# A change to a kernel

A Trainium2 kernel in raw Bass. Each change is traced through the code before it is run; then its result is given, and at the end why.

## The inputs

From the reference program:

~~~python
kernel_name = 'mk_adj_preln_d4_adj_r2_0abb9e'
~~~

The reference program's inputs, by name, type and shape:

~~~text
x: float32 [2048, 128]
adj: float32 [2048, 2048]
L0_gnn_W: float32 [128, 128]
L0_gnn_b: float32 [128]
L1_gnn_W1: float32 [64, 128]
L1_gnn_W2: float32 [64, 64]
L1_gnn_W3: float32 [64, 128]
L1_gnn_U1: float32 [2, 128, 128]
L1_gnn_U2: float32 [2, 128, 128]
L1_gnn_ln_g: float32 [128]
L1_gnn_ln_b: float32 [128]
L2_gnn_W: float32 [128, 128]
L3_gnn_weight: float32 [128, 128]
L3_gnn_bias: float32 [128]
~~~

## The kernel

This version passes the check below. Parts that the changes do not touch are left out, as marked.

~~~python
from contextlib import ExitStack, contextmanager
import numpy as np
import concourse.bass as bass
from concourse import mybir
ALU = mybir.AluOpType
ACT = mybir.ActivationFunctionType
AX = mybir.AxisListType
F32 = mybir.dt.float32
I32 = mybir.dt.int32
U8 = mybir.dt.uint8
P = 128
N = 2048
NT = N // P
DA = 64
BK = 512
G = BK // P
NB = NT // G
STEPS = 2
# ... lines 19 to 46 left out
class Steps:
# ... lines 48 to 53 left out
        self.eng.wait_ge(self.sem, self.base + self.n - back)
    def __call__(self, ins):
        self.put(ins)
        self.wait()
    def settle(self):
        self.eng.sem_inc(self.sem, 1)
        self.n += 1
    @contextmanager
    def loop(self, i, trips, each):
        at = self.base + self.n
        self.base, self.n = at + i * each, 0
        yield
        assert self.n == each, (self.n, each)
        self.base, self.n = at + trips * each, 0
def over(ap, shape):
    return ap.unsqueeze(2).to_broadcast(shape)
def gnn_kernel(nc, x, adj, W0, b0, W1, W2, W3, U1, U2, ln_g, ln_b, L2W, L3W, b3, out):
    x_rows = x.rearrange("(t p) c -> p t c", p=P)
    out_rows = out.rearrange("(t p) c -> p t c", p=P)
    adj_tiles = adj.rearrange("(t p) j -> p t j", p=P)
    keep_x1 = nc.dram_tensor("keep_x1", [N, P], F32).ap().rearrange("(t p) c -> p t c", p=P)
    keep_at = nc.dram_tensor("keep_at", [UNITS * P, NT * UNIT], F32).ap()\
        .rearrange("(u p) (j c) -> p u j c", p=P, c=UNIT)
    deg_dram = nc.dram_tensor("keep_degrees", [NT, P], F32).ap()
    with ExitStack() as ctx:
        def sb(name, shape, dt=F32):
            return ctx.enter_context(nc.sbuf_tensor(name, shape, dt))
        def sem(name):
            return ctx.enter_context(nc.semaphore(name))
        AT = sb("AT", [P, UNITS, NT, UNIT])
        row = AT[:, :, :, :].rearrange("p u j c -> p (u j c)").rearrange("p (r n) -> p r n", n=N)
        EA = sb("EA", [P, G, N])
        EB = row[:, 0:G, :]
        K = sb("K", [P, NT, P])
        hr = sb("hr", [P, NT, P])
        R = sb("R", [P, NT, P])
        XT = sb("XT", [P, N])
        XR = XT[:, :].rearrange("p (t c) -> p t c", c=P)
        keys = K[:, :, :].rearrange("p t c -> p (t c)")
        ST = [sb(f"ST{i}", [P, BK]) for i in range(2)]
        T = sb("T", [P, G, P])
        WT = sb("WT", [P, 9, P])
        BC = sb("BC", [P, 4, P])
        ident = sb("ident", [P, P])
        W0s = XT[:, 0:P]
        cands = [row[:, r, :] for r in (4, 5, 12, 13)]
        tied = row[:, 10, :]
        act_junk = [row[:, 8, 3 * BK:4 * BK].bitcast(U8), BC[:, :, :].rearrange("p m c -> p (m c)").bitcast(U8)]
        slab = AT[:, UNITS - 1, :, :]
        Xf = row[:, 11, :].rearrange("p (t c) -> p t c", c=P)
        unit_st = [row[:, 8, 2 * BK + q * UNIT:2 * BK + (q + 1) * UNIT] for q in range(2)]
        tops = [row[:, 9, (m + 1) * BK:(m + 1) * BK + SETS * G * TOP].rearrange("p (k e) -> p k e", k=G)
                for m in range(2)]
        lists = row[:, 9, 3 * BK:4 * BK]
        L, LS = [lists[:, m * G * WINDOW:(m + 1) * G * WINDOW].rearrange("p (k e) -> p k e", k=G) for m in range(2)]
        CUT, MK = [row[:, 9, m * BK + BK // 2:m * BK + BK // 2 + G * (WINDOW - 1)].rearrange("p (k e) -> p k e", k=G)
# ... lines 110 to 115 stand in the diff
        stg = [row[:, 8, i * BK:(i + 1) * BK] for i in range(2)]
        xa2T = row[:, 9, 0:BK]
        M = EA[:, 2, :].rearrange("p (t c) -> p t c", c=P)
        xs = EA[:, 1, 0:BK]
        hs = EA[:, 1, BK:2 * BK]
        U = EA[:, 0, :].rearrange("p (t c) -> p t c", c=P)
        rs = sb("rs", [P, NT])
        nd = sb("nd", [P, NT])
        cs = sb("cs", [P, NT])
        es = sb("es", [P, NT])
        esc = sb("esc", [P, NT])
        Dn = sb("Dn", [P, NT])
        ri = sb("ri", [P, NT])
        ndr = sb("ndr", [P, NT])
        ex = sb("ex", [P, 2, 3 * NT])
        sm = sb("sm", [P, 6, G])
        negmax = sb("negmax", [P, 2, G])
        mxv = sb("mxv", [P, 2])
        Z = sb("Z", [P, 2, G])
        ksum4 = sb("ksum4", [P, 4])
        ksum = sb("ksum", [P, 1])
        gs = sb("gs", [P, 7, G])
        mean, lnz, gap, top_ln, width, e_width, e_top = [gs[:, m, :] for m in range(7)]
        se = sb("se", [P, 18, G])
        soft, num, den, pa, pb, ahead, seen8, after, f_old = [se[:, m, :] for m in range(9)]
        odd_group = row[:, 9, 2 * BK - 9 * G:2 * BK].rearrange("p (m k) -> p m k", k=G)
        guesses = [se[:, 9:18, :], odd_group]
        Lw = sb("Lw", [P, G])
        below = sb("below", [P, 2, G])
        is_neg = sb("is_neg", [P, G], I32)
        sZ = sb("sZ", [P, 2, G])
        br = sb("br", [P, 8, G])
        new = sb("new", [P, 6, G])
        whalf = sb("whalf", [P, 2, G])
        Fv = sb("Fv", [P, G])
        up = sb("up", [P, G], I32)
        dn = sb("dn", [P, G], I32)
        uf = sb("uf", [P, G])
        ne = sb("ne", [P, G])
        bi = sb("bi", [P, 1], I32)
        s4 = sb("s4", [P, 6, G])
# ... lines 157 to 162 stand in the diff
        h3_rows = [T, U[:, 3 * G:4 * G, :]]
        kept_pos = [U[:, G * (q + 1):G * (q + 2), :] for q in range(2)]
        hy = EA[:, 1, 2 * BK:2 * BK + 12 * NT].rearrange("p (m t) -> p m t", t=NT)
        sqj = EA[:, 3, 0:BK].rearrange("p (k c) -> p k c", c=P)
        hm = EA[:, 1, 2 * BK + 12 * NT:2 * BK + 13 * NT].bitcast(I32)
        PS = ctx.enter_context(nc.psum_tensor("PS", [P, 8, BK], F32))
        def bank(b):
            return PS[:, b, :]
        def halves(b):
            return PS[:, b, :].rearrange("p (a c) -> p a c", c=UNIT)
        def rows(b):
            return PS[:, b, :].rearrange("p (k c) -> p k c", c=P)
        names = """in_x in_small ident_ok expo_ok wt_t wt_ok nat_sum nat_act at_t at_out pw_in pw_out h_ready h_t h_st
            s_mm s_out nd_ok deg_t deg_s deg_d1 deg_d2 y_ok ps_mm ps_st ps_t ps_u ps_row ps_z z_dma
            sums x1_ok late_in dve_steps act_steps pool_steps k_mm k_out t1_mm t1_out q_mm q_out
            logits_ok negmax_ok exp_ok round_steps kept_ok e_turned e_copied ex_mm ex_ok
# ... lines 179 to 185 stand in the diff
         ps_t, ps_u, ps_row, ps_z, z_dma, sums, x1_ok, late_in, dve_steps, act_steps, pool_steps,
         k_mm, k_out, t1_mm, t1_out, q_mm, q_out, logits_ok, negmax_ok, exp_ok, round_steps,
         kept_ok, e_turned, e_copied, ex_mm, ex_ok, ex_turned, exT_ok, z_mm, z_ok,
# ... lines 189 to 195 stand in the diff
        nat_eb = [sem(f"nat_eb{i}") for i in range(G)]
        nat_ring = [sem(f"nat_ring{i}") for i in range(3)]
        x1_dma = [sem(f"x1_dma{i}") for i in range(NB)]
        at_back = [sem(f"at_back{i}") for i in range(NB)]
        out_done = [sem(f"out_done{i}") for i in range(2)]
        one_from = {"pe": (s_mm, h_t, ps_t, xc_mm, mx_mm, h3_t),
                    "act": (h_st, s_out, ps_st, mx_sb), "dve": (ps_row,)}
        def start_at_one(eng, name):
            for s in one_from[name]:
                eng.sem_inc(s, 1)
        BOTH = (0, NB)
        MEANS = P
        LN_ROOTS = 3 * NB + 8
        AHEAD_BLOCKS = NB - 1
        RING = G * AHEAD_BLOCKS
        LN_ORDER = ((0, 0), (0, 1), (1, 0), (1, 1), (2, 0), (2, 1))
        ORDER = (2, 3, 1, 0)
        FRONT = (NT // 2, NT)
        REAR = (0, NT // 2)
        FINAL = (4, 5, 0, 3)
        ring = [row[:, r, :] for r in (14, 15, 11)]
        IN_EA = range(2 * G - 1, RING - 1)
        def natural(t):
            if t in IN_EA:
                return EA[:, t - IN_EA[0], :]
            return ring[t % 3] if t < RING else EB[:, t % G, :]
        def natural_in(t):
            if t in IN_EA:
                return nat_in[t - IN_EA[0]], 16 * (NB + 1)
            return (nat_ring[t % 3], 16 * (t // 3 + 1 if t < IN_EA[0] else 3)) if t < RING else (nat_eb[t % G], 16)
        def turned_at(b, h):
            return bank(4 + h)[:, 0:2 * P] if b == 2 else bank(7)[:, 2 * P:4 * P]
        def summed_at(b, h):
            return bank(6 + h)[:, 0:2 * P] if b == 2 else bank(7)[:, 2 * P:4 * P]
        x1_first = hr[:, G:2 * G, :]
        x2_first = hr[:, 2 * G:3 * G, :]
        early_g, early_b = hr[:, 3 * G, :], hr[:, 3 * G + 1, :]
        def normed_at(b, second):
            return LN_ORDER.index((b, second)) + 1
        def summed_by_act(t):
            return t % (2 * G) == 2 * G - 1
        def row_sum_done(t):
            by_act = sum(summed_by_act(s) for s in range(t + 1))
            return (nat_act, by_act) if summed_by_act(t) else (nat_sum, t + 1 - by_act)
        def half(gi, k):
            return 4 * (k % 2) if gi in BOTH else 0
        def sums_by(gi, m=0):
            step, g = gi // NB, gi % NB
            each = 2 * (3 + 2 * (G - 1) * (NB - 1))
            return each * step + (2 * m if g == 0 else 6 + 2 * (G - 1) * (2 * (g - 1) + m))
        def thresholds_by(gi, m=0):
            step, g = gi // NB, gi % NB
            return (3 + 2 * (NB - 1)) * step + (m if g == 0 else 3 + 2 * (g - 1) + m)
        block = ctx.enter_context(nc.Block())
        raw = hr
# ... lines 251 to 256 left out
        def _(sp):
# ... lines 258 to 273 left out
            with sp.Fori(0, UNITS) as u:
                sp.dma_start(keep_at[:, bass.ds(u, 1), :, :], AT[:, bass.ds(u, 1), :, :]).then_inc(at_saved, 16)
# ... lines 276 to 278 left out
            sp.wait_ge(at_saved, 16 * UNITS)
            sp.wait_ge(cs_ok, 1)
            sp.wait_ge(ps_mm, NB)
            for u in range(2 * UNITS):
                for h in range(2):
                    if u > 0:
                        sp.wait_ge(un_half, 2 * u + h - 1)
# ... lines 286 to 292 left out
            sp.wait_ge(un_half, 2 * UNITS)
# ... lines 294 to 298 left out
            sp.wait_ge(un_half, 4 * UNITS)
# ... lines 300 to 305 left out
            sp.wait_ge(exp_ok, 2 * NT)
# ... lines 307 to 310 left out
            sp.wait_ge(kept_ok, 2 * NB - 1)
            for t in IN_EA:
                natural_load(t)
            sp.wait_ge(sum_ok, sums_by(2 * NB - 1, 1) + 2 * (G - 1))
            for n, src in ((1, ln_g), (2, ln_b), (3, b3)):
                sp.dma_start(BC[:, n, :], src.unsqueeze(0).to_broadcast([P, P])).then_inc(bc_dma, 16)
            sp.wait_ge(m_mm, 4)
            natural_load(6)
            sp.wait_ge(m_mm, 6)
            natural_load(RING - 1)
            sp.wait_ge(m_mm, 7)
            back(7)
            sp.wait_ge(kept_ok, 2 * NB)
            for t in range(RING, NT):
                natural_load(t)
            sp.wait_ge(m_mm, RING)
            back(5)
            sp.wait_ge(z_ok, 2 * NT)
            for u in (4, 6, 3, 2):
                back(u)
            sp.wait_ge(m_mm, NT)
            back(0)
            back(1)
            for b in range(NB):
                sp.wait_ge(out_ok, b + 1)
                sp.dma_start(out_rows[:, b * G:(b + 1) * G, :], kept_pos[b % 2]).then_inc(out_done[b % 2], 16)
            for q in range(2):
                sp.wait_ge(out_done[q], 16 * NB // 2)
        @block.gpsimd
        def _(pool):
            pool.memset(ident[:, :], 0.0).then_inc(pool_steps, 1)
            pool.wait_ge(pool_steps, 1)
            pool.affine_select(out=ident[:, :], in_=ident[:, :], compare_op=ALU.not_equal, fill=1.0, base=0,
                               pattern=[[-1, P]], channel_multiplier=1).then_inc(ident_ok, 1)
            pool.memset(ex[:, 0, :], -0.5).then_inc(expo_ok, 1)
            pool.memset(ex[:, 1, :], 0.5).then_inc(expo_ok, 1)
            pool.wait_ge(ident_ok, 1)
            pool.wait_ge(expo_ok, 2)
            def power(dst, src, e, n, count):
                pool.wait_ge(pw_in, count)
                pool.tensor_tensor(dst, src, ex[:, e, 0:n], ALU.pow).then_inc(pw_out, 1)
            with pool.Fori(0, NB) as i:
                power(sm[:, 3, :], sm[:, 2, :], 0, G, i + 1)
            n = NB
            power(Dn[:, :], rs[:, :], 0, NT, n + 1)
            power(ndr[:, :], nd[:, :], 0, NT, n + 2)
            n += 2
            for b in range(NB):
                power(sm[:, 3, :], sm[:, 2, :], 0, G, n + 1 + b)
            n += NB
            power(esc[:, :], cs[:, :], 1, NT, n + 1)
            n += 1
            def norm_root(i):
                b, second = LN_ORDER[i]
                bt = slice(b * G, (b + 1) * G)
                pool.wait_ge(ln_sq, G * (i + 1))
                pool.tensor_scalar(nd[:, bt], nd[:, bt], 1.0 / P, LN_EPS, ALU.mult, ALU.add).then_inc(ln_var, 1)
                pool.wait_ge(ln_var, i + 1)
                pool.tensor_tensor(es[:, bt], nd[:, bt], ex[:, 0, 0:G], ALU.pow).then_inc(ln_pow, 1)
                pool.wait_ge(ln_pow, i + 1)
# ... lines 371 to 386 stand in the diff
            for h in range(2):
                for q in range(2):
                    cols = slice(2 * h, 2 * h + 2)
                    power(sm[:, 3 + 2 * q, cols], sm[:, 2 + 2 * q, cols], 0, 2, n + 1 + 2 * h + q)
            n += 4
            def roots(cols, done):
                c0, c1 = cols
                pool.wait_ge(h3_sq, done)
                pool.wait_ge(mx_sq, done)
                pool.tensor_tensor(hy[:, 3:5, c0:c1], hy[:, 0:2, c0:c1],
                                   ex[:, 1, 0:NT].rearrange("p (a b) -> p a b", a=2), ALU.pow).then_inc(roots_ok, 1)
            def inner_root(cols, count):
                power(hy[:, 3, cols[0]:cols[1]], hy[:, 0, cols[0]:cols[1]], 1, NT // 2, count)
            for i in range(NB - 1):
                power(sm[:, 3, :], sm[:, 2, :], 0, G, n + 1 + i)
            pool.wait_ge(bias_ok, 1)
            pool.tensor_tensor(hy[:, 5, :], hy[:, 2, :], ex[:, 1, 0:NT], ALU.pow).then_inc(roots_ok, 1)
            pool.wait_ge(roots_ok, 1)
            roots(FRONT, NT // 2)
            pool.wait_ge(roots_ok, 2)
            power(sm[:, 3, :], sm[:, 2, :], 0, G, n + NB)
            n += NB
            inner_root(FRONT, n + 1)
            pool.wait_ge(pw_out, n + 1)
            roots(REAR, NT)
            pool.wait_ge(roots_ok, 3)
            inner_root(REAR, n + 2)
            n += 2
            for b in range(NB):
                pool.wait_ge(fin_sq, G * (b + 1))
                power(sm[:, 2:4, :].rearrange("p a b -> p (a b)"), sm[:, 0:2, :].rearrange("p a b -> p (a b)"),
                      1, 2 * G, n + 1 + b)
        @block.tensor
        def _(pe):
            def turn(dst, src):
                p = src.shape[0]
                return pe.transpose(dst, src, ident[0:p, 0:p])
            start_at_one(pe, "pe")
            pe.wait_ge(ident_ok, 1)
            with pe.Fori(0, NB) as i:
                for s in range(G):
                    t = i * G + s
                    pe.wait_ge(nat_in[s], 16 * (i + 1))
                    for b in range(4):
                        pe.wait_ge(at_out, 4 * t + b + 1)
                        for k in range(4):
                            j = 4 * b + k
                            tr = turn(bank(4 + b)[:, k * P:(k + 1) * P], EA[:, s, j * P:(j + 1) * P])
                        tr.then_inc(at_t, 1)
                    if s == 2:
                        pe.wait_ge(h_ready, i + 1)
                        pe.wait_ge(h_st, 1 + i)
                        for k in range(4):
                            tr = turn(bank(0)[:, k * P:(k + 1) * P], T[:, k, :])
                        tr.then_inc(h_t, 1)
# ... lines 442 to 467 left out
            def unit_sums(u):
                p, c = u // UNITS, u % UNITS
                if u == UNITS:
                    pe.wait_ge(un_row, UNITS)
                if u > 0:
                    pe.wait_ge(un_st, u)
                    pe.wait_ge(un_row, min(u, UNITS))
                left = hr if p == 0 else Xf
                for j in range(NT):
                    if j % HALF == 0:
                        pe.wait_ge(slab_in[j // HALF], 16 * (u + 1))
                    mm = pe.matmul(bank(6)[:, 2 * P:4 * P], left[:, j, :], slab[:, j, :],
                                   start=(j == 0), stop=(j == NT - 1))
                    if j == HALF - 1:
                        mm.then_inc(un_half, 1)
                    if j == 0:
                        for k in range(2):
                            pe.matmul(bank(6)[:, (2 + k) * P:(3 + k) * P], left[:, 2 * c + k, :], ident[:, :],
                                      start=False, stop=False)
                mm.then_inc(un_half, 1)
            def unit_rows(u):
                p, c = u // UNITS, u % UNITS
                st = unit_st[u % 2]
                pe.wait_ge(un_st, u + 1)
                if p == 0:
                    for k in range(2):
                        tr = turn(bank(6)[:, (2 + k) * P:(3 + k) * P], st[:, k * P:(k + 1) * P])
                    tr.then_inc(un_t, 1)
                if u > 0:
                    pe.wait_ge(un_z, u)
# ... lines 498 to 500 left out
                mm.then_inc(un_pr, 1)
# ... lines 502 to 511 left out
            def keys_of(n):
                pe.wait_ge(h_st, 1 + NB + n + 1)
                pe.matmul(bank(n), WT[:, W3T, :], XT[:, n * BK:(n + 1) * BK],
                          start=True, stop=True).then_inc(k_mm, 1)
            def first_query():
                pe.matmul(bank(7)[0:DA, :], WT[:, W1T, 0:DA], XT[:, 0:BK], start=True, stop=True).then_inc(t1_mm, 1)
# ... lines 518 to 542 left out
            def queries(step, g):
                src = XT if step == 0 else xaT
                gi = NB * step + g
                if gi - 1 in BOTH:
                    pe.wait_ge(exp_ok, G * gi)
# ... lines 548 to 554 left out
                if issued > 0:
                    pe.wait_ge(un_z, issued)
                pe.matmul(bank(7)[0:DA, :], WT[:, W1T, 0:DA], src[:, g * BK:(g + 1) * BK], start=True, stop=True)\
# ... lines 558 to 571 left out
            def logit_part(to, k, n):
                half_rows = slice(0, DA) if n % 2 == 0 else slice(DA, P)
                return pe.matmul(bank(to + n), ST[1][half_rows, k * P:(k + 1) * P],
                                 keys[half_rows, n * BK:(n + 1) * BK], start=True, stop=True)
            def logits(step, g, k):
# ... lines 577 to 582 left out
                if used > 0:
                    pe.wait_ge(exp_ok, used)
# ... lines 585 to 612 left out
            def attend(step, g, k, between=None, normed=None):
                gi = NB * step + g
                left = hr if step == 0 else xa_rows
                if g == NB - 1:
                    pe.wait_ge(mask_ok, G * step + k + 1)
                elif k == 0:
                    pe.wait_ge(kept_ok, gi + 1)
                if k == 0:
                    pe.wait_ge(mean_ok, min(gi + 3, NB * (step + 1)))
                    pe.wait_ge(un_st, units_by(gi + 1))
                    pe.wait_ge(un_z, units_by(gi + 1))
# ... lines 624 to 634 left out
                def mults(b):
# ... lines 636 to 639 left out
                    for n in range(4):
                        j = 4 * b + n
                        mm = pe.matmul(bank(6)[:, 0:P], stg[b % 2][:, n * P:(n + 1) * P], left[:, j, :],
# ... lines 643 to 668 left out
            def rows_turned(b, h):
                pe.wait_ge(ln_y, G * (b + 1))
                if b == 0:
                    pe.wait_ge(un_z, 2 * UNITS)
# ... lines 673 to 695 left out
            def multiplied(t):
# ... lines 697 to 702 left out
                for n in range(4):
                    mm = pe.matmul(bank(n), hr[:, t, :], natural(t)[:, n * BK:(n + 1) * BK],
                                   start=(t == 0), stop=(t == NT - 1))
                mm.then_inc(m_mm, 1)
            def later_keys(n):
                pe.wait_ge(exT_ok, G * (n + 1))
                pe.matmul(bank(n), WT[:, W3T, :], xaT[:, n * BK:(n + 1) * BK],
                          start=True, stop=True).then_inc(k_mm, 1)
            for step in range(STEPS):
# ... lines 712 to 742 left out
                for g in range(NB):
                    more = g < NB - 1
                    if step == 0 and not more:
                        pe.wait_ge(exp_ok, NT)
# ... lines 747 to 749 left out
                    for k in range(G):
                        if g > 0:
                            attend(step, g - 1, k, (lambda: logits(step, g + 1, k + 1)) if more and k < G - 1 else None,
# ... lines 753 to 765 left out
                    if gi == 2 * NB - 2:
                        pe.wait_ge(exp_ok, 2 * NT)
# ... lines 768 to 789 left out
            def h2_turned(b):
                for k in range(4):
                    tr = turn(bank(4 + b)[:, k * P:(k + 1) * P], hr[:, b * G + k, :])
                tr.then_inc(h2_t, 1)
# ... lines 794 to 803 left out
            for n in range(NB):
                pe.wait_ge(m_st, n + 1)
                pe.wait_ge(h2_st, n + 1)
# ... lines 807 to 810 left out
            def own_part(b):
# ... lines 812 to 814 left out
                mm.then_inc(hw_mm, 1)
            def combined(i, part):
# ... lines 817 to 823 left out
                elif part == 1:
                    pe.wait_ge(h3_ok, i + 1)
                    pe.wait_ge(x2_ok, NB)
# ... lines 827 to 853 left out
            def last_rows(b):
                q = b % 2
                pe.wait_ge(ps_st, 1 + 2 * NB + b + 1)
                if b > 1:
                    pe.wait_ge(ps_row, 1 + 2 * NB + b - 1)
                    pe.wait_ge(fin_sq, G * (b - 1))
# ... lines 860 to 880 left out
        def _(act):
            def settle():
                act.sem_inc(act_steps, 1)
# ... lines 884 to 889 left out
            act.sem_inc(at_out, 4)
# ... lines 891 to 934 left out
            def hr_turned(b):
                act.wait_ge(h_t, 1 + NB + b + 1)
                copy(XT[:, b * BK:(b + 1) * BK], bank(b)).then_inc(h_st, 1)
            def keys_of(step, n):
                act.wait_ge(k_mm, 4 * step + n + 1)
                act.activation(keys[:, n * BK:(n + 1) * BK], bank(n), ACT.Copy,
# ... lines 941 to 969 left out
            def unit_sums(u):
                act.wait_ge(un_half, 2 * u + 2)
                if u > 1:
                    act.wait_ge(un_pr, u - 1)
                copy(unit_st[u % 2], bank(6)[:, 2 * P:4 * P]).then_inc(un_st, 1)
            def unit_rows(u):
                p, c = u // UNITS, u % UNITS
                if p == 0:
                    act.wait_ge(un_t, u + 1)
# ... lines 979 to 982 left out
                    o.then_inc(un_row, 1)
                act.wait_ge(un_pr, u + 1)
# ... lines 985 to 988 left out
                o.then_inc(un_z, 1)
# ... lines 990 to 992 left out
            def exponential(step, g, k):
                gi = NB * step + g
                E = EA if g % 2 == 0 else EB
                if k == 0 and gi > 1:
                    act.wait_ge(root_ok, gi - 1)
                    act.wait_ge(kept_ok, gi - 1)
                if k == 0 and gi == 1:
                    act.wait_ge(at_saved, 16 * UNITS)
                act.wait_ge(negmax_ok, G * gi + k + 1)
                b = half(gi, k)
                act.activation(E[:, k, :], PS[:, b:b + 4, :].rearrange("p a b -> p (a b)"), ACT.Exp,
                               bias=negmax[:, g % 2, k:k + 1],
                               accum_out=Z[:, g % 2, k:k + 1]).then_inc(exp_ok, 1)
                if k == G - 1:
                    act.wait_ge(exp_ok, G * gi + G)
                    act.activation(lnz, Z[:, g % 2, :], ACT.Ln, scale=1.0 / N).then_inc(lnz_ok, 1)
# ... lines 1009 to 1017 left out
            def sums_below(step, g, m, tiles):
# ... lines 1019 to 1022 left out
                act.wait_ge(th_ok, thresholds_by(gi, m) + 1)
                n += 2 * tiles[0] if g > 0 else 0
                for k in tiles:
                    for f, func in enumerate((ACT.Relu, ACT.Sign)):
                        if n > 1:
                            act.wait_ge(sum_ok, n - 1)
                        act.activation(act_junk[f], E[:, k, :], func, scale=-1.0, bias=th[:, k:k + 1],
                                       accum_out=below[:, f, k:k + 1]).then_inc(sum_ok, 1)
                        n += 1
            def attend(step, g, k, between=None, normed=None, inside=None):
# ... lines 1033 to 1064 left out
                if g == NB - 1 and k == 0:
                    act.wait_ge(kept_ok, gi + 1)
# ... lines 1067 to 1077 left out
            def first_norm(b):
                act.wait_ge(z_ok, NT + G * (b + 1))
                if b == 0:
                    act.wait_ge(un_half, 2 * UNITS)
# ... lines 1082 to 1116 left out
            for step in range(STEPS):
# ... lines 1118 to 1125 left out
                for g in range(NB):
                    last = sum(UNITS_IN[:NB * step + g + 1])
                    more = g < NB - 1
# ... lines 1129 to 1133 left out
                    if more:
# ... lines 1135 to 1144 left out
                    for k in range(G):
                        if g > 0:
                            attend(step, g - 1, k, (lambda: guess(step, g + 1)) if more and k == G - 1 else None, normed,
                                   inside=(lambda: exponential(step, g + 1, 1)) if more and k == 0 else None)
# ... lines 1149 to 1152 left out
                        if g > 0 and more and 0 < k < G - 1:
# ... lines 1154 to 1160 left out
                    if more:
# ... lines 1162 to 1191 left out
            for b in range(NB):
                act.wait_ge(h2_t, b + 1)
                copy(XT[:, b * BK:(b + 1) * BK], bank(4 + b)).then_inc(h2_st, 1)
# ... lines 1195 to 1241 left out
            for b in range(NB):
# ... lines 1243 to 1249 left out
                for k in range(G):
                    act.activation(sqj[:, k, :], rows(6 + q)[:, k, :], ACT.Square,
                                   accum_out=sm[:, 0, k:k + 1]).then_inc(fin_sq, 1)
                function(sm[:, 5, :], sm[:, 4, :], ACT.Tanh, 7 + b)
                act.wait_ge(fin_sq, G * (b + 1))
        @block.vector
        def _(dve):
# ... lines 1257 to 1265 left out
            def total(o, x0, op=ALU.add):
                return dve.tensor_reduce(o, x0, AX.X, op)
# ... lines 1268 to 1273 left out
            def scaled(dst, c, count):
# ... lines 1275 to 1278 left out
                dve.sem_inc(h_ready, 1)
# ... lines 1280 to 1282 left out
            v(dve.memset(fl[:, :], 0))
            dve.wait_ge(in_x, 16)
            dve.wait_ge(expo_ok, 2)
            sq_early = XT[:, BK:2 * BK].rearrange("p (k c) -> p k c", c=P)
# ... lines 1287 to 1304 left out
            dve.sem_inc(nd_ok, 1)
            v(ts(rs[:, :], nd[:, :], 1.0, ALU.add))
            dve.sem_inc(pw_in, 2)
# ... lines 1308 to 1323 left out
            sq_mid = EA[:, 2, 0:BK].rearrange("p (k c) -> p k c", c=P)
            junk0 = EA[:, 2, BK:2 * BK].bitcast(U8).rearrange("p (u c) -> p u c", c=UNIT)
# ... lines 1326 to 1333 left out
            for b in range(NB):
# ... lines 1335 to 1340 left out
                dve.sem_inc(ps_row, 1)
# ... lines 1342 to 1345 left out
                dve.sem_inc(x1_ok, 1)
# ... lines 1347 to 1352 left out
            def edge_degrees():
# ... lines 1354 to 1356 left out
                dve.sem_inc(cs_ok, 1)
# ... lines 1358 to 1360 left out
            sures = dve.alloc_register("sures")
            dve.reg_mov(sures, 0)
            more = [dve.alloc_register(f"more{i}") for i in range(4)]
# ... lines 1364 to 1375 left out
            def row_max(gi, k, odd=0):
                par, b = gi % 2, half(gi, odd)
                dve.wait_ge(logits_ok, G * gi + k + 1)
                v(dve.tensor_reduce(mxv[:, odd:odd + 1], PS[:, b:b + 4, :], AX.XY, ALU.max))
# ... lines 1380 to 1404 left out
            def guess_first(gi):
                q = guess_of[gi % 2]
                dve.wait_ge(exp_ok, G * gi + G)
                z = Z[:, gi % 2, :]
# ... lines 1409 to 1420 left out
            def bracket(w, gi):
                par = gi % 2
                z = Z[:, par, :]
                dve.wait_ge(root_ok, gi + 1)
                low = (1.0 - TOP_P) / N * (1.0 - 1e-5)
                w.put(ts(lo, z, low, ALU.mult))
                w.put(ts(br[:, 1, :], sZ[:, par, :], low ** 0.5, ALU.mult))
# ... lines 1428 to 1430 left out
                w.put(ts(new[:, 1:5:3, :], twice(sZ[:, par, :]), (0.45 / N) ** 0.5, ALU.mult, 0.95, ALU.min))
# ... lines 1432 to 1437 left out
            class Dyn:
                def __init__(self, sm_, reg, each):
                    self.sem, self.reg, self.each = sm_, reg, each
                    self.at, self.n = dve.snap(reg), 0
                def put(self, ins):
                    ins.then_inc(self.sem, 1)
                    self.n += 1
                def wait(self, back=0):
                    dve.wait_ge(self.sem, self.at + (self.n - back))
                def __call__(self, ins):
                    self.put(ins)
                    self.wait()
                def settle(self):
                    dve.sem_inc(self.sem, 1)
                    self.n += 1
                def end(self):
                    assert self.n == self.each, (self.n, self.each)
                    dve.reg_add(self.reg, self.reg, self.each)
            def any_row(w):
                w(dve.transpose(ft[:, :], fl[:, :]))
                w(dve.tensor_reduce(fl[:, 1:2], ft[:, :], AX.X, ALU.max))
            def load_more(c=0):
                for m in range(4):
                    dve.reg_load(more[m], fl[32 * m + c:32 * m + c + 1, 1:2])
                for m in range(1, 4):
                    dve.reg_add(more[0], more[0], more[m])
            def unfinished(w, window):
# ... lines 1465 to 1471 left out
                w(dve.tensor_reduce(fl[:, 0:1], s_(2), AX.X, ALU.max))
                any_row(w)
# ... lines 1474 to 1499 left out
            def more_rounds(E, gi, window):
                load_more()
                with dve.While(lambda: dve.snap(more[0])):
                    w = Dyn(round_steps, rounds, 38)
# ... lines 1504 to 1512 left out
                    w.end()
                    load_more()
# ... lines 1515 to 1519 left out
            def surplus_below(q, gi, m):
                dve.wait_ge(sum_ok, sums_by(gi, m) + 2 * (1 if gi in BOTH else G - 1))
# ... lines 1522 to 1598 left out
            def first_sums(E, gi, between):
# ... lines 1600 to 1605 left out
                dve.sem_inc(th_ok, 1)
# ... lines 1607 to 1618 left out
                dve.sem_inc(th_ok, 1)
# ... lines 1620 to 1626 left out
            def crossing(w, L, LS, n):
                scanned(w, L, LS, n, f_hi)
                w(ts(LS[:, :, 0:n - 1], LS[:, :, 0:n - 1], 0.0, ALU.is_ge, 4.0, ALU.mult))
                w(tt(L[:, :, 1:n], L[:, :, 1:n], LS[:, :, 0:n - 1], ALU.add))
                w(total(s_(0), L[:, :, :], ALU.min))
            def crossing_checked(q):
                n = WINDOW
                scanned(v, L, LS, n, q.fval)
                v.put(ts(s_(3), LS[:, :, n - 2], 0.0, ALU.is_lt))
                v(ts(MK[:, :, :], LS[:, :, 0:n - 1], 0.0, ALU.is_ge))
                v(tt(CUT[:, :, :], L[:, :, 1:n], MK[:, :, :], ALU.mult))
                v(stt(L[:, :, 1:n], MK[:, :, :], 4.0, ALU.mult, L[:, :, 1:n], ALU.add))
                v.put(total(s_(0), L[:, :, :], ALU.min))
                v.put(total(after, CUT[:, :, :], ALU.max))
                v.put(ts(s_(4), q.fval, 0.0, ALU.is_ge))
            def masked(w, E):
                for k in range(G):
                    w.put(stt(cands[k], E[:, k, :], s4[:, 0, k:k + 1], ALU.is_ge, E[:, k, :], ALU.mult,
                              accum_out=Sk[:, k:k + 1]))
            def ties(w):
                for k in range(G):
                    w(stt(tied, cands[k], s4[:, 0, k:k + 1], ALU.is_equal, cands[k], ALU.mult,
                          accum_out=Fv[:, k:k + 1]))
                w(ts(s_(3), s_(0), 1.5, ALU.mult))
                w(tt(fl[:, TIE:TIE + G], Fv[:, :], s_(3), ALU.is_gt))
            def cut(E, Tt, last):
                for k in range(G):
                    load_more(TIE + k)
                    with dve.If(dve.snap(more[0])):
                        c = Dyn(sure_steps, sures, 8)
                        c(stt(tied, E[:, k, :], s4[:, 0, k:k + 1], ALU.is_equal, E[:, k, :], ALU.mult,
                              accum_out=Fv[:, k:k + 1]))
                        whole, spare = (E[:, k, :], cands[k]) if last else (cands[k], E[:, k, :])
                        c.put(dve.tensor_tensor_scan(spare, tied, tied, 0.0, ALU.add, ALU.max))
                        c(tt(s4[:, 2, k:k + 1], Sk[:, k:k + 1], Tt[:, k:k + 1], ALU.subtract))
                        c(tt(s4[:, 2, k:k + 1], s4[:, 2, k:k + 1], Fv[:, k:k + 1], ALU.subtract))
                        c(tt(s4[:, 3, k:k + 1], s4[:, 0, k:k + 1], s4[:, 2, k:k + 1], ALU.subtract))
                        c(stt(tied, spare, s4[:, 3, k:k + 1], ALU.is_ge, tied, ALU.mult))
                        c(stt(whole, tied, -1.0, ALU.mult, whole, ALU.add, accum_out=Sk[:, k:k + 1]))
                        c.settle()
                        c.end()
            def surely(w, E, gi):
                bracket(w, gi)
                unfinished(w, TOP)
                w.settle()
                more_rounds(E, gi, TOP)
                for k in range(G):
                    under(w, E, hi, k)
                w.wait()
                w.settle()
                for k in range(G):
                    w.put(dve.max(V[:, k, :], cands[k]))
                w.wait()
                crossing(w, V, CU, TOP)
                masked(w, E)
# ... lines 1682 to 1688 stand in the diff
                v.put(tt(s_(5), seen8, s_(0), ALU.is_ge))
                v(tt(s_(4), after, s_(0), ALU.is_ge))
                v(tt(s_(3), s_(5), s_(3), ALU.max))
# ... lines 1692 to 1698 stand in the diff
                def next_max(k):
                    if left > 0:
                        row_max(gi + 1, k, k % 2)
                if gi in BOTH:
                    def early():
                        logit_mean(gi + 1)
                        next_max(0)
                    first_sums(E, gi, early)
                    third_sum(E, gi, lambda: next_max(1))
                else:
                    third_sum(E, gi, lambda: next_max(1))
                for k in range(G):
                    if gi > 0:
                        dve.wait_ge(e_turned, 4 * (G * (gi - 1) + k + 1))
                    if gi not in BOTH and k == 0:
                        next_max(2)
                    under(v, E, q.th, k, accum_out=Lw[:, k:k + 1])
                    v.wait()
                    if gi not in BOTH and k == 1:
                        next_max(3)
                    if k == G - 1:
                        v.put(tt(q.fval, q.spare, Lw[:, :], ALU.subtract))
                    for s in range(SETS):
                        if s == SETS // 2 and k < 2 and gi in BOTH:
                            next_max(k + 2)
                        if s == SETS // 2 and k == 2 and left > 0:
                            guess_gap(gi + 1)
                        v.put(dve.max(tops[0][:, k, s * TOP:(s + 1) * TOP], cands[k][:, s * N // SETS:(s + 1) * N // SETS]))
                    if k == 2 and left > 0:
                        guess_first(gi + 1)
                        dve.sem_inc(th_ok, 1)
                v.wait()
                v.put(total(seen8, tops[0][:, :, TOP - 1:SETS * TOP:TOP], ALU.max))
                for m in range(WINDOW // TOP):
                    if m > 0:
                        for k in range(G):
                            v.put(dve.match_replace(tops[m % 2][:, k, :], L[:, k, (m - 1) * TOP:m * TOP],
                                                    tops[(m - 1) % 2][:, k, :], 0.0))
                        v.wait()
                    for k in range(G):
                        v.put(dve.max(L[:, k, m * TOP:(m + 1) * TOP], tops[m % 2][:, k, :]))
                    v.wait()
# ... lines 1741 to 1747 stand in the diff
                    last_surplus(nq)
                    first_step(nq)
                    dve.sem_inc(th_ok, 1)
# ... lines 1751 to 1762 stand in the diff
                        m.wait()
                        m.end()
                    load_more(UNSURE)
                    with dve.If(dve.snap(more[0])):
                        w = Dyn(sure_steps, sures, 52)
                        surely(w, E, gi)
                        w.settle()
                        w.end()
                    cut(E, q.Tt, left == 0)
                if left == 0:
                    for k in range(G):
                        stt(cands[k], E[:, k, :], s4[:, 0, k:k + 1], ALU.is_ge, E[:, k, :], ALU.mult,
                            accum_out=Sk[:, k:k + 1]).then_inc(mask_ok, 1)
                    dve.wait_ge(mask_ok, G * (gi // NB + 1))
                else:
                    v.wait()
                v(ts(Sk[:, :], Sk[:, :], 1e-12, ALU.max))
                dve.reciprocal(rS[:, gi % 2, :], Sk[:, :]).then_inc(kept_ok, 1)
                if left > 0:
                    v(tt(pa, soft, nq.inv_slope, ALU.mult))
                    v(tt(num, num, pa, ALU.add))
                    last_tile(nq, gi + 1)
                    surplus_below(nq, gi + 1, 1)
                    last_surplus(nq)
                    next_step(nq, 0)
            for step in range(STEPS):
                dve.wait_ge(k_out, 4 * (step + 1))
                total(ksum[:, :], ksum4[:, :]).then_inc(ksum_ok, 1)
                row_maxima(NB * step)
                guess_gap(NB * step)
                guess_first(NB * step)
                if step == 0:
                    dve.wait_ge(at_saved, 16 * UNITS)
                    dve.wait_ge(ps_mm, NB)
                dve.sem_inc(th_ok, 1)
                for g in range(NB):
                    group(EA if g % 2 == 0 else EB, NB * step + g, NB - 1 - g)
            dve.wait_ge(late_in, 16)
            dve.wait_ge(h2_act, RING)
            dve.wait_ge(bc_dma, 3 * 16)
            sq = [ST[q][:, :].rearrange("p (k c) -> p k c", c=P) for q in range(2)]
            def tiles(b):
                return slice(b * G, (b + 1) * G)
            def mean_of():
                v.wait()
                v(ts(sm[:, 1, :], sm[:, 0, :], 1.0 / P, ALU.mult))
            def squared(x0, scratch, q):
                for k in range(G):
                    v.put(stt(scratch[:, k, :], x0[:, k, :], 1.0, ALU.mult, x0[:, k, :], ALU.mult,
                              accum_out=sm[:, 0, k:k + 1]))
                v.wait()
                v(ts(sm[:, 2 + 2 * q, :], sm[:, 0, :], 1.0 / P, ALU.mult, LN_EPS, ALU.add))
                dve.sem_inc(pw_in, 1)
            def biased(b):
                v(tt(K[:, tiles(b), :], K[:, tiles(b), :], BC[:, LNB, :].unsqueeze(1).to_broadcast(GP), ALU.add))
            def pair_squared(x0, scratch, q, cols):
# ... lines 1819 to 1823 left out
                dve.sem_inc(pw_in, 1)
            def normed_pair(b, h):
# ... lines 1826 to 1849 left out
                dve.sem_inc(h2_ok, 1)
# ... lines 1851 to 1854 left out
            for b in range(NB):
                dve.wait_ge(m_t, b + 1)
                v(tt(R[:, tiles(b), :], rows(4 + b), over(esc[:, tiles(b)], GP), ALU.mult))
                dve.sem_inc(y_ok, 1)
            for i in range(NB):
                b = ORDER[i]
                dve.wait_ge(hw_mm, i + 1)
                v(stt(K[:, tiles(b), :], rows(b), 1.0 / 9.0, ALU.mult, K[:, tiles(b), :], ALU.add))
                dve.sem_inc(x2_ok, 1)
# ... lines 1864 to 1867 left out
            dve.sem_inc(bias_ok, 1)
# ... lines 1869 to 1874 left out
            def artanh(cols, outs, between):
# ... lines 1876 to 1878 left out
                dve.sem_inc(af_in, 1)
# ... lines 1880 to 1890 left out
            def hyper_first(cols, roots, outs):
# ... lines 1892 to 1900 left out
                dve.wait_ge(roots_ok, roots)
# ... lines 1902 to 1907 left out
                dve.sem_inc(af_in, 1)
            def hyper_second(cols, outs, count):
# ... lines 1910 to 1937 left out
                dve.sem_inc(pw_in, 1)
# ... lines 1939 to 1948 left out
            def tangents(b):
# ... lines 1950 to 1954 left out
                dve.sem_inc(y_ok, 1)
            for i in range(NB):
# ... lines 1957 to 1966 left out
                dve.sem_inc(ps_row, 1)
# ... lines 1968 to 1976 left out
                dve.sem_inc(h3_ok, 1)
# ... lines 1978 to 1990 left out
            for b in range(NB):
# ... lines 1992 to 1997 left out
                dve.sem_inc(ps_row, 1)
# ... lines 1999 to 2002 left out
                dve.sem_inc(pw_in, 1)
# ... lines 2004 to 2010 left out
                dve.sem_inc(af_in, 1)
# ... lines 2012 to 2019 left out
                dve.sem_inc(out_ok, 1)
# ... lines 2021 to 2037 left out
~~~

## The check

Each version is built for the chip and then run in the instruction-level simulator with its race detector on. The run must end, and the outputs must be finite and agree with the reference within bounds. A version can fail by a data race, a semaphore race, a deadlock, NaN or inf, wrong values, a read of memory that it has not written, or a refusal by the build. The simulator fills memory that was never written with NaN and refuses most reads of bytes that still belong to an earlier tile.

## Change 1, to the kernel above

~~~diff
--- before.py
+++ after.py
@@ -110,6 +110,7 @@
                    for m in (1, 2)]
         V, CU = [lists[:, BK // 2 + m * G * TOP:BK // 2 + (m + 1) * G * TOP].rearrange("p (k e) -> p k e", k=G)
                  for m in range(2)]
+        doubts = row[0:1, 9, 2 * BK + 3 * P:3 * BK].bitcast(I32)
         junks = [row[:, 10, k * BK:(k + 1) * BK].bitcast(U8) for k in range(G)]
         xa_rows = row[:, 6, :].rearrange("p (t c) -> p t c", c=P)
         xaT = row[:, 7, :]
@@ -157,6 +158,7 @@
         clip = sb("clip", [P, 3])
         fl = sb("fl", [P, 32], I32)
         ft = sb("ft", [P, 32], I32)
+        any_doubt = sb("any_doubt", [1, 1], I32)
         ones = sb("ones", [P, WINDOW])
         Sk = sb("Sk", [P, G])
         rS = sb("rS", [P, 2, G])
@@ -179,7 +181,7 @@
             ex_turned exT_ok z_mm z_ok m_mm h2_ok m_st m_t xc_ok xc_t xc_st xc_mm h3_ok h3_t h3_st
             mx_mm mx_sb af_in af_out out_ok bc_dma root_ok z_summed h3_sq mx_sq
             sure_steps ksum_ok mean_mm mean_ok lnz_ok gap_ok guess_steps guess_ok
-            cs_ok at_saved un_half un_st un_t un_row un_pr un_z th_ok sum_ok roots_ok fin_sq bias_ok h2_t h2_st hw_mm x2_ok mask_ok
+            cs_ok at_saved un_half un_st un_t un_row un_pr un_z th_ok sum_ok roots_ok fin_sq bias_ok h2_t h2_st hw_mm x2_ok mask_ok doubt_ok doubt_in
             ln_steps ln_sq ln_var ln_pow ln_root ln_y ln_t ln_ts ln_x ln_x2 h2_act diag_ok early_in x2_dma"""
         (in_x, in_small, ident_ok, expo_ok, wt_t, wt_ok, nat_sum, nat_act, at_t, at_out, pw_in, pw_out,
          h_ready, h_t, h_st, s_mm, s_out, nd_ok, deg_t, deg_s, deg_d1, deg_d2, y_ok, ps_mm, ps_st,
@@ -189,7 +191,7 @@
          m_mm, h2_ok, m_st, m_t, xc_ok, xc_t, xc_st, xc_mm, h3_ok, h3_t, h3_st, mx_mm, mx_sb, af_in,
          af_out, out_ok, bc_dma, root_ok, z_summed, h3_sq, mx_sq, sure_steps,
          ksum_ok, mean_mm, mean_ok, lnz_ok, gap_ok, guess_steps, guess_ok,
-         cs_ok, at_saved, un_half, un_st, un_t, un_row, un_pr, un_z, th_ok, sum_ok, roots_ok, fin_sq, bias_ok, h2_t, h2_st, hw_mm, x2_ok, mask_ok,
+         cs_ok, at_saved, un_half, un_st, un_t, un_row, un_pr, un_z, th_ok, sum_ok, roots_ok, fin_sq, bias_ok, h2_t, h2_st, hw_mm, x2_ok, mask_ok, doubt_ok, doubt_in,
          ln_steps, ln_sq, ln_var, ln_pow, ln_root, ln_y, ln_t, ln_ts, ln_x, ln_x2, h2_act, diag_ok, early_in, x2_dma) = [sem(n) for n in names.split()]
         slab_in = [sem(f"slab_in{i}") for i in range(2)]
         nat_in = [sem(f"nat_in{i}") for i in range(G)]
@@ -371,16 +373,19 @@
                 pool.tensor_tensor(ri[:, bt], Dn[:, bt], es[:, bt], ALU.mult).then_inc(ln_root, 1)
                 pool.wait_ge(ln_root, i + 1)
             for gi in range(STEPS * NB):
-                if gi == STEPS * NB - 1:
+                pool.wait_ge(exp_ok, G * gi + G)
+                if gi > 1:
+                    pool.wait_ge(kept_ok, gi - 1)
+                pool.tensor_tensor(sZ[:, gi % 2, :], Z[:, gi % 2, :], ex[:, 1, 0:G], ALU.pow).then_inc(root_ok, 1)
+                if gi == STEPS * NB - 2:
                     pool.wait_ge(un_z, 2 * UNITS)
                     pool.wait_ge(early_in, 3 * 16)
                     pool.tensor_tensor(WT[:, U1T, :], ident[:, :], early_g, ALU.mult).then_inc(diag_ok, 1)
                     pool.wait_ge(diag_ok, 1)
                     norm_root(0)
-                pool.wait_ge(exp_ok, G * gi + G)
-                if gi > 1:
-                    pool.wait_ge(kept_ok, gi - 1)
-                pool.tensor_tensor(sZ[:, gi % 2, :], Z[:, gi % 2, :], ex[:, 1, 0:G], ALU.pow).then_inc(root_ok, 1)
+                if gi % NB < NB - 1:
+                    pool.wait_ge(doubt_ok, gi - gi // NB + 1)
+                    pool.dma_start(doubts, fl[:, 0:1]).then_inc(doubt_in, 16)
             pool.wait_ge(root_ok, 2 * NB)
             for i in range(1, len(LN_ORDER)):
                 norm_root(i)
@@ -1682,7 +1687,7 @@
                 w.wait()
                 ties(w)
                 any_row(w)
-            def doubtful():
+            def doubtful(left):
                 v.wait()
                 v(tt(s_(3), s_(3), s_(4), ALU.max))
                 v.put(tt(fl[:, TIE:TIE + G], after, s_(0), ALU.is_ge))
@@ -1692,7 +1697,10 @@
                 v.put(dve.tensor_reduce(fl[:, UNSURE:UNSURE + 1], s_(3), AX.X, ALU.max))
                 v(tt(s_(4), s_(4), s_(3), ALU.max))
                 v(dve.tensor_reduce(fl[:, 0:1], s_(4), AX.X, ALU.max))
-                any_row(v)
+                if left > 0:
+                    dve.sem_inc(doubt_ok, 1)
+                else:
+                    any_row(v)
             def group(E, gi, left):
                 q = guess_of[gi % 2]
                 nq = guess_of[1 - gi % 2]
@@ -1741,7 +1749,7 @@
                 if left > 1:
                     logit_mean(gi + 2)
                 crossing_checked(q)
-                doubtful()
+                doubtful(left)
                 if left > 0:
                     last_tile(nq, gi + 1)
                     surplus_below(nq, gi + 1, 0)
@@ -1751,12 +1759,19 @@
                     remember(nq, 0)
                 if left > 1:
                     row_max(gi + 2, 0)
-                load_more()
                 if left > 0:
+                    dve.wait_ge(doubt_in, 16 * (gi - gi // NB + 1))
+                    v(dve.tensor_reduce(any_doubt[:, :], doubts, AX.X, ALU.max))
+                    dve.reg_load(more[0], any_doubt[0:1, 0:1])
                     masked(v, E)
+                else:
+                    load_more()
                 with dve.If(dve.snap(more[0])):
                     if left > 0:
                         v.wait()
+                        m = Dyn(sure_steps, sures, 2)
+                        any_row(m)
+                        m.end()
                     else:
                         m = Dyn(sure_steps, sures, G)
                         masked(m, E)
~~~

### Trace

1. The hunks, in order.
- `doubts`: partition 0 of row 9, columns 1408 to 1535, as I32.
- `any_doubt`: a new [1,1] I32 tensor.
- `doubt_ok` and `doubt_in` are added at the same place in the name string and in the tuple.
- Pool loop: the root now comes first, the `norm_root(0)` block moves from the head of gi=7 to the tail of gi=6, and a DMA `fl[:, 0:1]` to `doubts` is added for gi 0,1,2,4,5,6.
- `doubtful(left)`: `any_row` is replaced by an increment of `doubt_ok` when left > 0.
- `group`: passes `left`, waits on `doubt_in`, reduces `doubts` and loads one register. `any_row` moves into the If under a `Dyn` of 2.

2. Does `doubts` overlap a live part of row 9? With BK=512 its start is 1024+384=1408 and its end 1536, so it has 128 elements. `xa2T` is 0..511, `odd_group` is 988..1023, and `lists` starts at 1536. `CUT` and `MK` start at 768 and 1280 and are G*(WINDOW-1) long. L and LS lie before V at BK//2 inside `lists`, so 8*WINDOW ≤ 256 if they do not overlap, and WINDOW ≤ 32. MK then ends by 1280+124=1404, below 1408. `tops[1]` starts at 1024. `tops[0]`, of the same length, must stay short of `CUT` at 768 if disjoint, which gives at most 256 columns and an end at 1280. The values of SETS and WINDOW are left out, but the layout fits these bounds.

3. Who else writes row 9? The initial save reads AT. Before its first group DVE executes `dve.wait_ge(at_saved, 16 * UNITS)`, and the pool DMA follows `doubt_ok`, so the save is ordered first. The slab is unit UNITS-1, whose rows are 14 and 15 by the ring's use. `back(4)` follows `sp.wait_ge(z_ok, 2 * NT)`, which needs the last attention and therefore the last kept groups. DVE's wait on `doubt_in` precedes those, so that overwrite is ordered too.

4. Counts. The formula gi - gi//NB + 1 gives 1,2,3 for gi 0,1,2 and 4,5,6 for gi 4,5,6. Groups 3 and 7 have left=0, with no increment, DMA or wait. DVE increments `doubt_ok` once per left>0 group, giving 1 to 6. The DMA adds 16, and DVE waits for 16, 32, ..., 96. The next DMA cannot start before the next `doubt_ok`, which lies behind DVE's wait for the full previous count. Two DMAs never share the semaphore in flight, which is the hazard that the Trainium skill's DMA page describes.

5. Is `fl[:, 0:1]` complete when the DMA reads it? `v(dve.tensor_reduce(fl[:, 0:1], ...))` puts and waits, and then `dve.sem_inc(doubt_ok, 1)` runs. A sequencer increment alone does not show completion, but the wait inside `v` does. The next writers of fl are `any_row`, `unfinished` and `ties` inside the If, or a later group. All come after the `doubt_in` wait, so write-after-read is closed. The next DMA's overwrite of `doubts` follows `v(dve.tensor_reduce(any_doubt...))`, which was awaited.

6. DMA legality. The source is 128 partitions by one I32 and the destination is one partition by 128 I32: equal counts and dtype, no cast, no accumulate. The partition step is in dim 0 only. The destination is contiguous and its byte start is a multiple of four. The two shapes differ, [1,128] against [128,1]. No printed line shows whether the builder wants equal shapes, so a small chance of a refusal stays.

7. The reduce. It reads [1,128] I32 and writes [1,1] I32 along X with max on partition 0. Small flags are exact in fp32. The old code reduced the I32 `ft` in the same form. `any_doubt[0:1, 0:1]` is written and awaited before `reg_load`, so nothing unwritten is read. Every element of `doubts` is written by the DMA.

8. Is the condition equivalent? The old one summed column 0's maximum over the four 32-partition blocks. The new one takes the maximum over all 128 rows. For non-negative flags both are nonzero together. Inside the If, `load_more(UNSURE)` and the loads with `TIE + k` in `cut` read `fl[32m+c, 1:2]`, which only `any_row` refreshes. `any_row(m)` runs first in that body for left>0, and in `doubtful` for left=0. It makes two `w(...)` calls, matching `Dyn(sure_steps, sures, 2)`, and `m.end()` advances the register by 2. The next `Dyn` snaps the new value. When the If is skipped neither the semaphore nor the register moves.

9. `masked(v, E)` is issued before the If in both versions. Inside there is only `v.wait()`, with no static increment, so v's count does not depend on the branch. Outside, `else: v.wait()` still covers the skipped case before `Sk` is used.

10. Does the pool's new blocking make a cycle for ordinary groups? DVE in group gi needs exp_ok of gi+1 before `doubtful`, through `guess_first(gi + 1)`. ACT's `exponential(gi+1)` needs `root_ok` gi and `kept_ok` gi. Root number gi is that of group gi-1, which needs doubt DMAs only up to gi-2. `bracket` in group gi waits for `root_ok` gi+1, now issued before doubt DMA gi. At gi=2 root 3 precedes DMA 3, and root 4 follows it when group 3 runs. No cycle appears.

11. gi=6: the pool passes `un_z` 16, `early_in` 48 and `norm_root(0)`, which waits for `ln_sq` 4, before DMA 6. DVE's group 6 waits for DMA 6 before raising `kept_ok` to 7. Do any of the three need `kept_ok` 7? `first_norm(0)` waits for z_ok NT+4, the attention of step 1 group 0, which needs `kept_ok` 5, plus `un_half` 16. SP waits for `un_half` 4*UNITS before exp_ok 2*NT, and only then for `kept_ok` 7, which places the units early. The calls to `first_norm(0)` and the `UNITS_IN` values are left out. If either falls behind the attention of group 6, this is a deadlock.

12. What the old order says. The block stood between root 7 and the wait for exp_ok 32, and in the new code it stands in the same place in the pool's stream. Putting it ahead of DMA 6 also avoids the opposite cycle, in which ACT needs `ln_root` before the exponentials of group 7 while DVE awaits exp_ok 32 before `doubtful`. That fits norm 0 belonging to the work before `kept_ok` 7, though no printed line proves it.

13. The moved block's operands are unchanged: it writes WT's U1T, `nd`, `es`, `ri`. Its stream position between roots 7 and 8 is also unchanged, so its races are as before.

14. Space. The large tensors through `ident` sum to 131072+32768+24576+8192+4096+2048+4608+2048+512=209920 bytes. The printed small ones add about 2.5 KB, giving about 212400 against about 212,800. The new tensor adds 4 bytes before padding. Padding is left out, so the total is not closed, but the growth is tiny. The two extra semaphores come out of the 256 on the core, of which some are reserved.

15. Weighing. The riskiest new access is the DMA into `doubts`, closed by `dve.wait_ge(doubt_in, 16 * (gi - gi // NB + 1))` and by the awaited flag before `doubt_ok`. The remaining doubt is a deadlock at gi=6 through `ln_sq` or `un_z`, resting on unseen lines, followed by a builder refusal. The forecast is a pass.

Verdict before the run: it passes the check (chance of passing: 77 in 100).

### Result

The version passed the check. It also gave the right result on a Trainium2 chip.

## Why change 1 passed

A near version deadlocked:

~~~text
DeadlockException: Deadlock detected!
simulate(): machine quiescent with 9 timeline(s) still parked — deadlock:
  Core 0: ACT waits for PL, PL waits for DVE, DVE waits for PE, PE waits for ACT.
  The program has branches, so an instruction said to be still to come may never run.
  Core 0: ACT is stuck at I-4708 (Activation, kernel.py:1097): ln_root (Sem208) is 0 and must be >= 1. PL I-331 (TensorTensor, kernel.py:373) would add 1, but comes 6 instructions after I-321, where PL is stuck; 5 more instructions would add to it.
[cut]
~~~

From that version to this one:

~~~diff
--- before.py
+++ after.py
@@ -374,5 +374,9 @@
                 pool.wait_ge(ln_root, i + 1)
             for gi in range(STEPS * NB):
-                if gi == STEPS * NB - 1:
+                pool.wait_ge(exp_ok, G * gi + G)
+                if gi > 1:
+                    pool.wait_ge(kept_ok, gi - 1)
+                pool.tensor_tensor(sZ[:, gi % 2, :], Z[:, gi % 2, :], ex[:, 1, 0:G], ALU.pow).then_inc(root_ok, 1)
+                if gi == STEPS * NB - 2:
                     pool.wait_ge(un_z, 2 * UNITS)
                     pool.wait_ge(early_in, 3 * 16)
@@ -380,8 +384,4 @@
                     pool.wait_ge(diag_ok, 1)
                     norm_root(0)
-                pool.wait_ge(exp_ok, G * gi + G)
-                if gi > 1:
-                    pool.wait_ge(kept_ok, gi - 1)
-                pool.tensor_tensor(sZ[:, gi % 2, :], Z[:, gi % 2, :], ex[:, 1, 0:G], ALU.pow).then_inc(root_ok, 1)
                 if gi % NB < NB - 1:
                     pool.wait_ge(doubt_ok, gi - gi // NB + 1)
~~~

The easiest place to break is group 6. DVE there runs `guess_first(gi + 1)`, which waits for `exp_ok` 32, before `doubtful(left)` raises `doubt_ok` to 6. The group 7 exponentials must therefore not depend on anything Pool does after `pool.wait_ge(doubt_ok, gi - gi // NB + 1)`.

The line that keeps this right is `if gi == STEPS * NB - 2:`, placed after root 7 and ahead of that wait. `norm_root(0)` is then issued before Pool blocks on DVE. In the near version the block opened group 7 behind the wait of group 6. Its run shows ACT stuck on `ln_root`, value 0, whose increment comes 6 Pool instructions after I-321. The rest of the ring is DVE on PE and PE on ACT, so DVE was parked on a signal of PE and not on `exp_ok` itself, which ACT raises. The cut message does not name the semaphore at I-321. The two versions differ only in whether the block stands behind the `doubt_ok` wait and its DMA, and the message has Pool waiting for DVE, which raises `doubt_ok`.

The kernel before the change had no Pool wait on `doubt_ok`, and that protected it with the block at the head of group 7. The rule comes from the code and the message: before waiting on another engine, an in-order stream must issue what that engine's path to the awaited increment needs. The given result covers the chip as well; the near version on a chip is not run.

The trace in hindsight. The forecast was right. Step 12 decided it: it places the block between root 7 and `exp_ok` 32 and names a cycle close to the one that the near version met: ACT needs `ln_root` while DVE has not reached `doubtful`. The step has DVE waiting for `exp_ok` 32, whereas the message has DVE waiting for PE and PE for ACT. The recounts hold: waits of 16 to 96, `doubt_ok` 1 to 6, `doubts` at 1408 to 1535, 209920 bytes. Steps 2, 11 and 12 leaned on left-out lines: SETS and WINDOW, and `first_norm` and `UNITS_IN`. Step 6 left the [128,1] to [1,128] copy open. The pass settles that the builder takes it, that the space fits, and that `ln_sq`, `un_z` and `early_in` do not close a cycle at group 6.

To carry over. When a new wait on another engine is added to an in-order stream, list every later increment in that stream and check that the awaited engine's path does not need one of them. Do this with real numbers for the trip next to any block run on one trip only.
